# A change to a kernel

A Trainium2 kernel in raw Bass. Each change is traced through the code before it is run; then its result is given, and at the end why.

## The inputs

From the reference program:

~~~python
kernel_name = 'mk_seq_preln_d1_jaxref_r8_724a04'
_drawn_inputs = setup_inputs
def setup_inputs(seed: int=0):
    np.random.seed(seed)
    _w = jnp.asarray
    def _L0_attn_setup():
        import jax, jax.numpy as jnp
        import numpy as np
        B, S, D, H = (4, 1024, 128, 16)
        HD = D // H
        def elu_feature_map(x):
            return jax.nn.elu(x) + 1.0
        key = jax.random.key(seed)
        k1, k2, k3 = jax.random.split(key, 3)
        x = jax.random.normal(k1, (B, S, D), dtype=jnp.float32)
        w_qkv = jax.random.normal(k2, (3 * D, D), dtype=jnp.float32) * D ** (-0.5)
        w_out = jax.random.normal(k3, (D, D), dtype=jnp.float32) * D ** (-0.5)
        return {'x': x, 'w_qkv': w_qkv, 'w_out': w_out}
    _L0_attn_in = _L0_attn_setup()
    def _L0_ffn_setup():
        import jax, jax.numpy as jnp
        import numpy as np
        import math
        B, S, H, I, E = (4, 256, 128, 512, 8)
        TOP_K = 2
        CAPACITY_FACTOR = 1.25
        key = jax.random.key(seed)
        k1, k2, k3, k4, k5 = jax.random.split(key, 5)
        x = jax.random.normal(k1, (B, S, H), dtype=jnp.float32)
        W_router = jax.random.normal(k2, (E, H), dtype=jnp.float32) * (1.0 / math.sqrt(H))
        b_router = jnp.zeros((E,), dtype=jnp.float32)
        experts_inter = jax.random.normal(k3, (E, H, I), dtype=jnp.float32) * 0.02
        experts_out = jax.random.normal(k4, (E, I, H), dtype=jnp.float32) * 0.02
        return {'x': x, 'W_router': W_router, 'b_router': b_router, 'experts_inter': experts_inter, 'experts_out': experts_out}
    _L0_ffn_in = _L0_ffn_setup()
    _d = {'L0_attn_x': _L0_attn_in['x'], 'L0_attn_w_qkv': _L0_attn_in['w_qkv'], 'L0_attn_w_out': _L0_attn_in['w_out'], 'L0_ffn_W_router': _L0_ffn_in['W_router'], 'L0_ffn_b_router': _L0_ffn_in['b_router'], 'L0_ffn_experts_inter': _L0_ffn_in['experts_inter'], 'L0_ffn_experts_out': _L0_ffn_in['experts_out']}
    _x0 = _d['L0_attn_x']
    _d['L0_attn_x'] = jax.random.normal(jax.random.fold_in(jax.random.key(seed), 1), (8, 1024, 128), dtype=_x0.dtype)
    del _x0
    return _d
def setup_inputs(seed=0):
    import zlib
    import numpy as np
    out = dict(_drawn_inputs(seed))
    spreads = {'L0_ffn_b_router': (0.0, 0.8)}
    factors = {'L0_ffn_experts_inter': 2.682}
    for name, (base, spread) in spreads.items():
        noise = np.random.default_rng([zlib.crc32(name.encode()), seed]).standard_normal(out[name].shape)
        drawn = base * np.exp(spread * noise) if base else spread * noise
        out[name] = jnp.asarray(drawn.astype(out[name].dtype))
    for name, factor in factors.items():
        out[name] = (out[name] * factor).astype(out[name].dtype)
    return out
~~~

## The kernel

This version passes the check below. Parts that the changes do not touch are left out, as marked.

~~~python
from contextlib import ExitStack
import concourse.bass as bass
from concourse import mybir
F32 = mybir.dt.float32
BF16 = mybir.dt.bfloat16
I32 = mybir.dt.int32
U32 = mybir.dt.uint32
ALU = mybir.AluOpType
ACT = mybir.ActivationFunctionType
AX = mybir.AxisListType
P = 128
HEADS = 16
TOP = 2
LN_EPS = 1e-5
NORM_MIN = 1e-6
ON_QUEUE = 16
# ... lines 17 to 19 left out
        self.n, self.u, self.half = n, parity, half
# ... lines 21 to 28 left out
def wait(eng, sem, value, most=None):
    if isinstance(value, int):
        if most is not None:
            value = min(value, most)
        if value <= 0:
            return
    eng.wait_ge(sem, value)
class Chain:
    def __init__(self, eng, sem, per):
        self.eng, self.sem, self.per = eng, sem, per
    def begin(self, b):
        self.base, self.j = b.n * self.per, 0
    def link(self, ins):
        self.j += 1
        assert self.j <= self.per
        ins.then_inc(self.sem, 1)
        self.eng.wait_ge(self.sem, self.base + self.j)
    def end(self):
        assert self.j == self.per, (self.j, self.per)
def moe_layer(nc, x, w_qkv, w_out, w_router, b_router, w_inter, w_exp_out, out):
    NB, S, D = x.shape
    E, _, I = w_inter.shape
    TILES = S // P
    CH = 2
    TC = TILES // CH
# ... lines 54 to 59 left out
    PAY = D + E + 1
# ... lines 61 to 68 left out
    with ExitStack() as ctx:
        def sb(name, shape, dt=F32):
            return ctx.enter_context(nc.sbuf_tensor(name, shape, dt))
        def sem(name):
            return ctx.enter_context(nc.semaphore(name))
        bank = [ctx.enter_context(nc.psum_tensor(f"bank{i}", [P, 512], F32)) for i in range(8)]
        ident = sb("ident", [P, P])
        ident_bf = sb("ident_bf", [P, P], BF16)
        before = sb("before", [P, P], BF16)
# ... lines 78 to 80 left out
        number_e = sb("number_e", [P, TILES, E])
        base_e = sb("base_e", [P, TILES, E])
        bias_e = sb("bias_e", [P, E])
        w_raw = sb("w_raw", [P, 4, P])
# ... lines 85 to 90 stand in the diff
        st2 = sb("st2", [P, TILES, 6])
        ln1 = sb("ln1", [P, 10, TILES])
        ln2 = sb("ln2", [P, 2, 10, TILES])
        xn = sb("xn", [P, 2, TILES, D + 1])
# ... lines 95 to 104 left out
        on = sb("on", [P, CH, 512])
        ot = sb("ot", [P, CH, 512])
        x1 = sb("x1", [P, 2, TILES, D])
        pay = sb("pay", [P, 2, TILES, PAY])
        x1t = sb("x1t", [P, CH, 512])
        logit = sb("logit", [P, TILES, E])
        top_val = sb("top_val", [P, TILES, 8])
        top_idx = sb("top_idx", [P, TILES, 8], U32)
# ... lines 113 to 119 stand in the diff
        over = sb("over", [P, TILES, E])
        place = sb("place", [P, TILES, E])
        place_k = sb("place_k", [P, TOP, TILES, E])
        mask_bf = sb("mask_bf", [P, TILES, E], BF16)
        seen = sb("seen", [P, E], F32)
        seen_bf = sb("seen_bf", [P, E], BF16)
        choice = sb("choice", [P, TOP, TILES])
        spot = sb("spot", [P, 2, TOP, TILES], I32)
        rows = sb("rows", [P, 2, ET, PAY])
        w1 = sb("w1", [P, 2, I])
        w2 = sb("w2", [P, 2, IB, D])
        rt_t = sb("rt_t", [P, 2, PAIR * P])
        hid = sb("hid", [P, 2, IB, PAIR * P])
        yo = sb("yo", [P, 2, ET, D])
        w_in, wr_in = sem("w_in"), sem("wr_in")
        x_in = [sem(f"x_in{u}") for u in range(2)]
# ... lines 136 to 143 stand in the diff
        k_relu, q_relu, k_exp, q_exp = (sem(s) for s in ("k_relu", "q_relu", "k_exp", "q_exp"))
        phik_ready, phiq_ready = sem("phik_ready"), sem("phiq_ready")
        g_half, g_made, g_kept, g_turned, gt_kept, kv_made, kvn_ready = (
            sem(s) for s in ("g_half", "g_made", "g_kept", "g_turned", "gt_kept", "kv_made", "kvn_ready"))
        o_made, o_chain, o_ready = sem("o_made"), sem("o_chain"), sem("o_ready")
        o_turned = [sem(f"o_turned{c}") for c in range(CH)]
        ot_ready = [sem(f"ot_ready{c}") for c in range(CH)]
        y_made, x1_ready = sem("y_made"), sem("x1_ready")
        x1_stored = [sem(f"x1_stored{u}") for u in range(2)]
        b_chain, var2, ln2_log, root2, ln2_ready, pay_x = (
            sem(s) for s in ("b_chain", "var2", "ln2_log", "root2", "ln2_ready", "pay_x"))
        x1_turned = [sem(f"x1_turned{c}") for c in range(CH)]
# ... lines 156 to 162 stand in the diff
        rows_in = [sem(f"rows_in{u}") for u in range(2)]
        w1_in = [sem(f"w1_in{u}") for u in range(2)]
        w2_in = [sem(f"w2_in{u}") for u in range(2)]
        r_turned, rt_ready, h_made, h_act, h_dve, e_made, yo_ready = (
            sem(s) for s in ("r_turned", "rt_ready", "h_made", "h_act", "h_dve", "e_made", "yo_ready"))
        added = [sem(f"added{u}") for u in range(2)]
        b_t0, b_t1, b_k, b_q, b_g, b_o0, b_o1, b_y = bank
        o_bank = [b_o0, b_o1]
        b_t = [b_t0, b_t1]
        GT0, KV0 = 160, 320
        POS0 = TILES * E
        LOOP = (3, 7)
        def run(eng, step):
            for t in range(-1, LOOP[0]):
                step(Seq.fixed(t) if t >= 0 else None, t)
# ... lines 178 to 191 stand in the diff
                pair([Seq(i * 2, 0, i), Seq(i * 2 + 1, 1, i)])
        def run_experts(eng, expert):
            run_pairs(eng, lambda pair: [expert(e) for e in pair])
        block = ctx.enter_context(nc.Block())
        @block.sync
        def _(sp):
            def load_x(b):
                wait(sp, x_in[b.u], b.half * ON_QUEUE)
                sp.dma_start(xs[:, b.n].rearrange("p t d -> p (t d)"), x_v[b.n]).then_inc(x_in[b.u], ON_QUEUE)
            load_x(Seq.fixed(0))
            sp.dma_start(w_raw[:, 0:3, :], w_qkv.rearrange("(c p) d -> p c d", p=P)).then_inc(w_in, ON_QUEUE)
            sp.dma_start(w_raw[:, 3, :], w_out).then_inc(w_in, ON_QUEUE)
            sp.dma_start(wr_raw[:], w_router).then_inc(w_in, ON_QUEUE)
            sp.dma_start(bias_e[:], b_router.rearrange("(a e) -> a e", a=1).to_broadcast([P, E])).then_inc(wr_in, ON_QUEUE)
            load_x(Seq.fixed(1))
            sp.wait_ge(empty_set, 2)
            for e in range(E):
                sp.dma_start(places_v[e], empty[:].rearrange("p t c -> p (t c)")).then_inc(empty_stored, ON_QUEUE)
# ... lines 210 to 212 left out
            def load_expert(e):
                wait(sp, e_made, (e.half - 1) * 2 * NCH + (e.u + 1) * NCH)
                wait(sp, added[e.u], e.half * ET * ON_QUEUE)
                sp.dma_start(rows[:, e.u].rearrange("p t c -> p (t c)"), places_v[e.n]).then_inc(rows_in[e.u], ON_QUEUE)
                sp.dma_start(w1[:, e.u], w_inter[e.n]).then_inc(w1_in[e.u], ON_QUEUE)
                sp.dma_start(w2[:, e.u], w2_v[e.n]).then_inc(w2_in[e.u], ON_QUEUE)
            with sp.Fori(0, NB // 2) as i:
                for u in range(2):
                    sp.wait_ge(x1_ready, (i * 2 + u) * CH + CH)
                    sp.dma_start(out_v[i * 2 + u], x1[:, u].rearrange("p t d -> p (t d)")).then_inc(x1_stored[u], ON_QUEUE)
            for u in range(2):
                sp.wait_ge(sent[u], NB // 2 * TILES * TOP * ON_QUEUE)
# ... lines 225 to 230 left out
        def _(pool):
            g = nc.gpsimd
            g.memset(ident[:], 0.0).then_inc(const_z, 1)
            g.memset(before[:], 1.0).then_inc(const_z, 1)
# ... lines 235 to 240 stand in the diff
            g.affine_select(out=before[:], in_=before[:], compare_op=ALU.is_gt, fill=0.0, base=0,
                            pattern=[[1, P]], channel_multiplier=-1).then_inc(const_done, 1)
            g.affine_select(out=head_mask[:], in_=head_mask[:], compare_op=ALU.is_ge, fill=0.0, base=0,
# ... lines 244 to 247 left out
            g.affine_select(out=head_mask[:], in_=head_mask[:], compare_op=ALU.is_ge, fill=0.0, base=HD - 1,
                            pattern=[[HD, HEADS], [0, HD]], channel_multiplier=-1).then_inc(const_done, 1)
            g.affine_select(out=head_sel[:], in_=head_sel[:], compare_op=ALU.is_ge, fill=0.0, base=HD - 1,
                            pattern=[[HD, HEADS]], channel_multiplier=-1).then_inc(const_done, 1)
            g.iota(number_e[:], pattern=[[0, TILES], [1, E]], base=0, channel_multiplier=0,
                   allow_small_or_imprecise_dtypes=True).then_inc(const_done, 1)
            g.iota(base_e[:], pattern=[[0, TILES], [CAP, E]], base=int(FAR), channel_multiplier=0,
                   allow_small_or_imprecise_dtypes=True).then_inc(const_done, 1)
            for u in range(2):
                g.iota(pay[:, u, :, D + E].bitcast(I32), pattern=[[1, TILES]], base=(u - 2) * S,
                       channel_multiplier=TILES).then_inc(payload_ids, 1)
            def send(b):
                for t in range(TILES):
# ... lines 261 to 266 stand in the diff
                            out=places, out_offset=bass.IndirectOffsetOnAxis(ap=spot[:, b.u, k, t:t + 1], axis=0),
                            in_=pay[:, b.u, t, :], in_offset=None, bounds_check=E * CAP - 1,
                            oob_is_err=False).then_inc(sent[b.u], ON_QUEUE)
            with pool.Fori(0, NB // 2) as i:
                for u in range(2):
                    send(Seq(i * 2 + u, u, i))
            def add(e):
                if e.u == 1:
                    pool.wait_ge(added[0], (e.half + 1) * (ET * ON_QUEUE))
                else:
                    pool.wait_ge(added[1], e.half * (ET * ON_QUEUE))
                for m in range(NCH):
                    for stored in x1_stored:
                        pool.wait_ge(stored, NB // 2 * ON_QUEUE)
                    pool.wait_ge(yo_ready, e.n * NCH + (m + 1))
                    pool.sem_inc(pool_going, 1)
                    for k in range(PAIR):
                        t = m * PAIR + k
                        g.indirect_dma_start(
                            out=out_rows,
                            out_offset=bass.IndirectOffsetOnAxis(ap=rows[:, e.u, t, D + E:PAY].bitcast(I32), axis=0),
                            in_=yo[:, e.u, t, :], in_offset=None, bounds_check=NB * S - 1, oob_is_err=False,
                            compute_op=ALU.add).then_inc(added[e.u], ON_QUEUE)
            run_experts(pool, add)
            for u in range(2):
                pool.wait_ge(added[u], E // 2 * ET * ON_QUEUE)
# ... lines 293 to 309 stand in the diff
                def make_kv():
                    pe.wait_ge(gt_kept, bb.n + 1)
                    mm(b_g[:, KV0:KV0 + P], gt_sb[:], w_t[:, 2, :], start=True, stop=True).then_inc(kv_made, 1)
                def make_kq(c):
                    pe.wait_ge(xt_ready[c], a.n + 1)
                    wait(pe, phik_ready, a.n * CH + c)
                    for k in range(TC):
                        ins = mm(b_k[:, k * P:(k + 1) * P], xt[:, c, k * P:(k + 1) * P], w_t[:, 1, :],
                                 start=True, stop=True)
                    ins.then_inc(k_made, 1)
# ... lines 320 to 327 stand in the diff
                    for j in range(TILES):
                        m = mask_bf[:, j:j + 1, :]
                        if j < TILES - 1:
                            mm(pos[:, j + 1:, :], ident_bf[:], m.to_broadcast([P, TILES - 1 - j, E]),
                               start=False, stop=False)
                        ins = mm(pos, before[:], m.to_broadcast([P, TILES, E]), start=False, stop=(j == TILES - 1))
                    ins.then_inc(pos_made, 1)
                def make_o(c):
                    if c == 0:
                        pe.wait_ge(kvn_ready, bb.n + 1)
                        pe.wait_ge(phiq_ready, bb.n * CH + CH)
                    wait(pe, o_ready, bb.n * CH + c)
                    for k in range(TC):
                        ins = mm(o_bank[k // 2][:, (k % 2) * 256:(k % 2) * 256 + ON],
                                 phiqt[:, bb.u, c, k * P:(k + 1) * P], kvn[:], start=True, stop=True)
                    ins.then_inc(o_made, 1)
                def make_g(c):
                    pe.wait_ge(phik_ready, a.n * CH + (c + 1))
                    if c == 0:
                        wait(pe, kvn_ready, a.n)
                    for k in range(TC):
                        ins = mm(b_g[:, 0:D + 1], phik[:, c, k * P:(k + 1) * P], xn[:, a.u, c * TC + k, :],
                                 start=(c == 0 and k == 0), stop=(c == 1 and k == TC - 1))
                    ins.then_inc(g_made if c else g_half, 1)
# ... lines 352 to 372 stand in the diff
                        ins = mm(b_y[:, k * P:(k + 1) * P], ot[:, c, k * P:(k + 1) * P], w_t[:, 3, :],
                                 start=True, stop=True)
                    ins.then_inc(y_made, 1)
# ... lines 376 to 383 stand in the diff
                                 start=True, stop=True)
                    if c == 1:
                        ins.then_inc(logits_made, 1)
                if a:
                    turn_x(0)
                    turn_x(1)
                if bb:
# ... lines 391 to 425 stand in the diff
                def turn_rows(m):
                    if m == 0:
                        pe.wait_ge(rows_in[e.u], (e.half + 1) * ON_QUEUE)
                    wait(pe, rt_ready, e.n * NCH + (m - 1))
# ... lines 430 to 433 left out
                def hidden(m):
                    if m == 0:
                        pe.wait_ge(w1_in[e.u], (e.half + 1) * ON_QUEUE)
# ... lines 437 to 465 left out
                expert_out(m)
            run_pairs(pe, pair)
        @block.scalar
# ... lines 469 to 475 stand in the diff
                    nc.scalar.copy(xt[:, c, :], b_t[c][:]).then_inc(xt_ready[c], 1)
                def exps_kq(c):
                    for made, relu, ready, src, dst in (
                            (k_made, k_relu, phik_ready, b_k, kx), (q_made, q_relu, phiq_ready, b_q, qx)):
                        act.wait_ge(made, a.n * CH + (c + 1))
                        wait(act, ready, (a.n - 1) * CH + (c + 1))
                        f(dst[:, c, :], src[:], ACT.Relu, scale=-1.0).then_inc(relu, 1)
                    for relu, done, dst in ((k_relu, k_exp, kx), (q_relu, q_exp, qx)):
                        act.wait_ge(relu, a.n * CH + (c + 1))
                        f(dst[:, c, :], dst[:, c, :], ACT.Exp, scale=-1.0).then_inc(done, 1)
                def keep_ot(c):
                    act.wait_ge(o_turned[c], bb.n + 1)
                    wait(act, y_made, (bb.n - 1) * CH + (c + 1))
                    nc.scalar.copy(ot[:, c, :], b_t[c][:]).then_inc(ot_ready[c], 1)
                def keep_x1t(c):
                    act.wait_ge(x1_turned[c], c_.n + 1)
                    wait(act, logits_made, c_.n)
                    nc.scalar.copy(x1t[:, c, :], b_t[c][:]).then_inc(x1t_ready[c], 1)
                def rough_root(s, ln, var, log, root):
                    act.wait_ge(var, s.n + 1)
# ... lines 496 to 501 stand in the diff
                        wait(act, sent[c_.u], c_.half * (TILES * TOP * ON_QUEUE))
                    for j in tiles:
                        ins = f(pay[:, c_.u, j, 0:D], x1[:, c_.u, j, :], ACT.Identity,
                                bias=ln2[:, c_.u, 9, j:j + 1], scale=ln2[:, c_.u, 8, j:j + 1])
                    if tiles[-1] == TILES - 1:
                        ins.then_inc(pay_x, 1)
                if a:
                    keep_xt(0)
# ... lines 510 to 520 stand in the diff
                    act.wait_ge(g_made, a.n + 1)
                    wait(act, kvn_ready, a.n)
                    nc.scalar.copy(g_sb[:], b_g[:, 0:D + 1]).then_inc(g_kept, 1)
# ... lines 524 to 541 stand in the diff
                for m in range(NCH):
                    v = (e.u * NCH + m) % 2
                    act.wait_ge(r_turned, e.n * NCH + (m + 1))
                    wait(act, h_made, e.n * NCH + (m - 1))
                    nc.scalar.copy(rt_t[:, v, :], bank[v][:, 0:PAIR * P]).then_inc(rt_ready, 1)
                    act.wait_ge(h_made, e.n * NCH + (m + 1))
                    wait(act, e_made, e.n * NCH + (m - 1))
# ... lines 549 to 551 left out
        def _(dve):
            v = nc.vector
            v.memset(empty[:], 0.0).then_inc(empty_set, 1)
            dve.wait_ge(empty_set, 1)
            v.memset(empty[:, :, D + E].bitcast(I32), NB * S).then_inc(empty_set, 1)
            v.memset(xn[:, :, :, D:D + 1], 1.0)
# ... lines 558 to 564 stand in the diff
                ch.link(v.tensor_tensor(ln[:, 3, :], st[:, :, 2], st[:, :, 5], ALU.add))
                v.tensor_scalar(ln[:, 2, :], ln[:, 0, :], 0.5, None, ALU.mult)
                ch.link(v.tensor_tensor(ln[:, 1, :], ln[:, 1, :], ln[:, 1, :], ALU.mult))
                ch.link(v.scalar_tensor_tensor(out=ln[:, 3, :], in0=ln[:, 1, :], scalar=D / 4.0, in1=ln[:, 3, :],
                                               op0=ALU.mult, op1=ALU.add))
                v.tensor_scalar(ln[:, 4, :], ln[:, 3, :], 1.0 / D, LN_EPS, ALU.mult, ALU.add).then_inc(var, 1)
            def newton(ch, ln):
                ch.link(v.tensor_tensor(ln[:, 7, :], ln[:, 6, :], ln[:, 6, :], ALU.mult))
                ch.link(v.scalar_tensor_tensor(out=ln[:, 7, :], in0=ln[:, 7, :], scalar=-0.5, in1=ln[:, 4, :],
                                               op0=ALU.mult, op1=ALU.mult))
# ... lines 575 to 581 stand in the diff
                    for h in range(2):
                        src = o_bank[h][:].rearrange("p (k n) -> p k n", n=256)[:, :, D:ON]
                        ins = v.tensor_scalar(nrm[:, c, h * 2 * HEADS:(h + 1) * 2 * HEADS].rearrange("p (k n) -> p k n", k=2),
                                              src, NORM_MIN, None, ALU.max)
                    och.link(ins)
                    och.link(v.reciprocal(rnrm[:, c, :], nrm[:, c, :]))
                    for h in range(2):
                        src = o_bank[h][:].rearrange("p (k n) -> p k n", n=256)[:, :, 0:D]
                        r = rnrm[:, c, h * 2 * HEADS:(h + 1) * 2 * HEADS].rearrange("p (k h a) -> p k h a", k=2, a=1)
                        ins = v.tensor_tensor(
                            on[:, c, h * 256:(h + 1) * 256].rearrange("p (k h j) -> p k h j", k=2, j=HD),
                            src.rearrange("p k (h j) -> p k h j", j=HD), r.to_broadcast([P, 2, HEADS, HD]), ALU.mult)
                    ins.then_inc(o_ready, 1)
                def feature_map(c):
                    dve.wait_ge(k_exp, a.n * CH + (c + 1))
                    wait(dve, g_made if c else g_half, a.n)
                    v.scalar_tensor_tensor(out=phik[:, c, :], in0=b_k[:], scalar=0.0, in1=kx[:, c, :],
                                           op0=ALU.max, op1=ALU.add).then_inc(phik_ready, 1)
                    dve.wait_ge(q_exp, a.n * CH + (c + 1))
                    wait(dve, o_made, (a.n - 1) * CH)
                    v.scalar_tensor_tensor(out=phiqt[:, a.u, c, :], in0=b_q[:], scalar=0.0, in1=qx[:, c, :],
                                           op0=ALU.max, op1=ALU.add).then_inc(phiq_ready, 1)
                def mask_kv():
                    dve.wait_ge(kv_made, bb.n + 1)
                    wait(dve, o_made, bb.n * CH)
                    v.tensor_tensor(kvn[:, 0:D], b_g[:, KV0:KV0 + P], head_mask[:].rearrange("p h j -> p (h j)"),
                                    ALU.mult)
                    v.tensor_scalar(kvn[:, D:ON], head_sel[:], g_sb[:, D:D + 1], None, ALU.mult).then_inc(kvn_ready, 1)
                def residual(c):
                    dve.wait_ge(y_made, bb.n * CH + (c + 1))
                    if c == 0:
                        wait(dve, x1_stored[bb.u], bb.half * ON_QUEUE)
                        wait(dve, pay_x, bb.n - 1)
                    half = x1[:, bb.u, c * TC:(c + 1) * TC, :]
                    v.tensor_tensor(half, b_y[:].rearrange("p (t d) -> p t d", d=D),
                                    xs[:, bb.n, c * TC:(c + 1) * TC, :], ALU.add).then_inc(x1_ready, 1)
                    dve.wait_ge(x1_ready, bb.n * CH + (c + 1))
                    for k in range(TC):
                        ins = v.bn_stats(st2[:, c * TC + k, :], half[:, k, :])
# ... lines 621 to 653 stand in the diff
                    v.tensor_tensor(expo[:], logit[:], top_val[:, :, 0:1].to_broadcast([P, TILES, E]),
                                    ALU.subtract).then_inc(shifted, 1)
                    for k in range(TILES):
# ... lines 657 to 695 stand in the diff
                    nch.begin(n_)
                    dve.wait_ge(x_in[n_.u], (n_.half + 1) * ON_QUEUE)
                    for k in range(TILES):
                        ins = v.bn_stats(st1[:, k, :], xs[:, n_.n, k, :])
# ... lines 700 to 737 stand in the diff
                    w = (e.u * NCH + m) % 2
                    dve.wait_ge(h_made, e.n * NCH + (m + 1))
                    wait(dve, e_made, e.n * NCH + (m - 1))
# ... lines 741 to 743 left out
                    if m == 0:
                        wait(dve, added[e.u], e.half * (ET * ON_QUEUE))
# ... lines 746 to 772 left out
~~~

## The check

Each version is built for the chip and then run in the instruction-level simulator with its race detector on. The run must end, and the outputs must be finite and agree with the reference within bounds. A version can fail by a data race, a semaphore race, a deadlock, NaN or inf, wrong values, a read of memory that it has not written, or a refusal by the build. The simulator fills memory that was never written with NaN and refuses most reads of bytes that still belong to an earlier tile.

## Change 1, to the kernel above

~~~diff
--- before.py
+++ after.py
@@ -85,6 +85,8 @@
         wr_raw = sb("wr_raw", [E, P])
         w_t = sb("w_t", [P, 4, P])
         wr_t = sb("wr_t", [P, E])
+        ones_f = sb("ones_f", [P, P])
+        wr_sum = sb("wr_sum", [P, E])
         empty = sb("empty", [P, ET, PAY])
         xs = sb("xs", [P, NB, TILES, D])
         st1 = sb("st1", [P, TILES, 6])
@@ -113,7 +115,8 @@
         expo = sb("expo", [P, TILES, E])
         total = sb("total", [P, 2, TILES])
         weight = sb("weight", [P, TILES, E])
-        chosen = sb("chosen", [P, 2, TOP, TILES, E])
+        chosen = sb("chosen", [P, TOP, TILES, E])
+        offset = sb("offset", [P, TILES, E])
         either = sb("either", [P, TILES, E])
         taken = sb("taken", [P, E])
         base_m = sb("base_m", [P, TILES, E])
@@ -136,8 +139,10 @@
         const_z, const_done, payload_ids = sem("const_z"), sem("const_done"), sem("payload_ids")
         empty_set, empty_stored = sem("empty_set"), sem("empty_stored")
         ones_set = sem("ones_set")
+        wr_summed, wr_sum_kept = sem("wr_summed"), sem("wr_sum_kept")
         w_turned, w_kept = sem("w_turned"), sem("w_kept")
-        n_chain, var1, ln1_log, root1, xn_ready = (sem(s) for s in ("n_chain", "var1", "ln1_log", "root1", "xn_ready"))
+        n_chain, var1, ln1_log, root1, ln1_ready, xn_ready = (
+            sem(s) for s in ("n_chain", "var1", "ln1_log", "root1", "ln1_ready", "xn_ready"))
         x_turned = [sem(f"x_turned{c}") for c in range(CH)]
         xt_ready = [sem(f"xt_ready{c}") for c in range(CH)]
         k_made, q_made = sem("k_made"), sem("q_made")
@@ -156,7 +161,7 @@
         x1t_ready = [sem(f"x1t_ready{c}") for c in range(CH)]
         logits_made, logits_kept, c_chain, shifted, exps, mask_ready = (
             sem(s) for s in ("logits_made", "logits_kept", "c_chain", "shifted", "exps", "mask_ready"))
-        d_chain, places_read = sem("d_chain"), sem("places_read")
+        d_chain, places_read, offset_chain = sem("d_chain"), sem("places_read"), sem("offset_chain")
         pool_going = sem("pool_going")
         pos_made, spots_ready = sem("pos_made"), sem("spots_ready")
         sent = [sem(f"sent{u}") for u in range(2)]
@@ -178,14 +183,14 @@
             with eng.Fori(0, (LOOP[1] - LOOP[0]) // 2) as i:
                 for k in range(2):
                     step(Seq(i * 2 + (LOOP[0] + k), (LOOP[0] + k) % 2, i + (LOOP[0] + k) // 2), LOOP[0] + k)
-            for t in range(LOOP[1], NB + 3):
+            for t in range(LOOP[1], NB + 2):
                 step(Seq.fixed(t), t)
         def stages(b, t):
             def at(k):
                 if not 0 <= t - k < NB:
                     return None
                 return Seq.fixed(t - k) if b is None else b.shift(-k)
-            return at(-1), at(0), at(1), at(2), at(3)
+            return at(-1), at(0), at(1), at(2)
         def run_pairs(eng, pair):
             pair([Seq.fixed(0), Seq.fixed(1)])
             with eng.Fori(1, E // 2) as i:
@@ -235,6 +240,7 @@
             g.memset(head_mask[:], 1.0).then_inc(const_z, 1)
             g.memset(head_sel[:], 1.0).then_inc(const_z, 1)
             g.memset(ones_bf[:], 1.0).then_inc(const_done, 1)
+            g.memset(ones_f[:], 1.0).then_inc(const_done, 1)
             pool.wait_ge(const_z, 4)
             g.affine_select(out=ident[:], in_=ident[:], compare_op=ALU.not_equal, fill=1.0, base=0,
                             pattern=[[-1, P]], channel_multiplier=1).then_inc(const_done, 1)
@@ -261,6 +267,7 @@
                     for k in range(TOP):
                         if t == 0 and k == 0:
                             pool.wait_ge(empty_stored, E * ON_QUEUE)
+                            pool.wait_ge(pay_x, b.n + 1)
                             pool.wait_ge(spots_ready, b.n + 1)
                             pool.sem_inc(pool_going, 1)
                         g.indirect_dma_start(
@@ -293,17 +300,17 @@
         @block.tensor
         def _(pe):
             mm, turn = nc.tensor.matmul, nc.tensor.transpose
-            pe.wait_ge(const_done, 7)
+            pe.wait_ge(const_done, 8)
             pe.wait_ge(w_in, 3 * ON_QUEUE)
             for c in range(4):
                 turn(b_t0[:, c * P:(c + 1) * P], w_raw[:, c, :], ident[:])
             turn(b_t1[:, 0:E], wr_raw[:], ident[0:E, 0:E]).then_inc(w_turned, 1)
             def step(b, t):
-                n_, a, bb, c_, d_ = stages(b, t)
+                n_, a, bb, c_ = stages(b, t)
                 def turn_x(c):
                     if c == 0:
                         pe.wait_ge(xn_ready, a.n + 1)
-                    wait(pe, x1t_ready[c], a.n - 2)
+                    wait(pe, ot_ready[c], a.n - 1)
                     for k in range(TC):
                         ins = turn(b_t[c][:, k * P:(k + 1) * P], xn[:, a.u, c * TC + k, 0:D], ident[:])
                     ins.then_inc(x_turned[c], 1)
@@ -320,8 +327,7 @@
                     wait(pe, phiq_ready, a.n * CH + c)
                     mm(b_q[:], w_t[:, 0, :], xt[:, c, :], start=True, stop=True).then_inc(q_made, 1)
                 def positions():
-                    pe.wait_ge(mask_ready, d_.n + 1)
-                    wait(pe, x1_ready, (d_.n + 2) * CH, NB * CH)
+                    pe.wait_ge(mask_ready, c_.n + 1)
                     pos = b_y[:, POS0:2 * POS0].rearrange("p (t e) -> p t e", e=E)
                     mm(pos, ones_bf[:], seen_bf[:].rearrange("p (a e) -> p a e", a=1).to_broadcast([P, TILES, E]),
                        start=True, stop=False)
@@ -352,21 +358,20 @@
                 def turn_o(c):
                     pe.wait_ge(o_ready, bb.n * CH + (c + 1))
                     wait(pe, xt_ready[c], bb.n + 2, NB)
+                    wait(pe, x1t_ready[c], bb.n)
                     for k in range(TC):
                         ins = turn(b_t[c][:, k * P:(k + 1) * P], on[:, c, k * P:(k + 1) * P], ident[:])
                     ins.then_inc(o_turned[c], 1)
                 def turn_x1(c):
-                    if c == 0:
-                        pe.wait_ge(pay_x, c_.n + 1)
-                    wait(pe, ot_ready[c], c_.n + 2, NB)
-                    for k in range(TC):
-                        ins = turn(b_t[c][:, k * P:(k + 1) * P], pay[:, c_.u, c * TC + k, 0:D], ident[:])
+                    pe.wait_ge(x1_ready, c_.n * CH + CH)
+                    wait(pe, xt_ready[c], c_.n + 3, NB)
+                    for k in range(TC):
+                        ins = turn(b_t[c][:, k * P:(k + 1) * P], x1[:, c_.u, c * TC + k, :], ident[:])
                     ins.then_inc(x1_turned[c], 1)
                 def make_y(c):
                     pe.wait_ge(ot_ready[c], bb.n + 1)
                     if c == 0:
-                        wait(pe, logits_kept, bb.n - 1)
-                        wait(pe, places_read, bb.n - 1)
+                        wait(pe, places_read, bb.n)
                     else:
                         pe.wait_ge(x1_ready, bb.n * CH + 1)
                     for k in range(TC):
@@ -376,8 +381,8 @@
                 def route(c):
                     pe.wait_ge(x1t_ready[c], c_.n + 1)
                     if c == 0:
-                        wait(pe, x1_ready, (c_.n + 2) * CH, NB * CH)
-                        wait(pe, places_read, c_.n)
+                        pe.wait_ge(x1_ready, c_.n * CH + CH)
+                        pe.wait_ge(wr_sum_kept, 1)
                     for k in range(TC):
                         j = c * TC + k
                         ins = mm(b_y[:, j * E:(j + 1) * E], x1t[:, c, k * P:(k + 1) * P], wr_t[:],
@@ -391,35 +396,33 @@
                     make_kv()
                 if a:
                     make_kq(0)
-                if d_:
-                    positions()
-                if bb:
-                    make_o(0)
-                if a:
-                    make_kq(1)
-                    make_g(0)
-                if bb:
-                    make_o(1)
-                    turn_o(0)
-                if a:
-                    make_g(1)
-                if bb:
-                    turn_o(1)
                 if c_:
                     turn_x1(0)
-                if bb:
-                    make_y(0)
-                if c_:
                     turn_x1(1)
                 if bb:
-                    make_y(1)
+                    make_o(0)
                 if c_:
                     route(0)
                     route(1)
                 if a:
+                    make_kq(1)
+                    make_g(0)
+                if bb:
+                    make_o(1)
+                    turn_o(0)
+                if a:
+                    make_g(1)
+                if c_:
+                    positions()
+                if bb:
+                    turn_o(1)
+                    make_y(0)
+                    make_y(1)
+                if a:
                     pe.wait_ge(g_kept, a.n + 1)
                     turn(b_g[:, GT0:GT0 + P], g_sb[:, 0:D], ident[:]).then_inc(g_turned, 1)
             pe.wait_ge(w_kept, 1)
+            mm(b_y[:, 0:E], ones_f[:], wr_t[:], start=True, stop=True).then_inc(wr_summed, 1)
             run(pe, step)
             pe.wait_ge(spots_ready, NB)
             def expert(e):
@@ -469,7 +472,7 @@
         def _(act):
             f = nc.scalar.activation
             def step(b, t):
-                n_, a, bb, c_, d_ = stages(b, t)
+                n_, a, bb, c_ = stages(b, t)
                 def keep_xt(c):
                     act.wait_ge(x_turned[c], a.n + 1)
                     wait(act, q_made, (a.n - 1) * CH + (c + 1))
@@ -496,6 +499,15 @@
                     f(ln[:, 5, :], ln[:, 4, :], ACT.Ln).then_inc(log, 1)
                     act.wait_ge(log, s.n + 1)
                     f(ln[:, 6, :], ln[:, 5, :], ACT.Exp, scale=-0.5).then_inc(root, 1)
+                def first_norm(tiles):
+                    if tiles[0] == 0:
+                        act.wait_ge(ln1_ready, n_.n + 1)
+                        wait(act, g_made, n_.n - 1)
+                    for j in tiles:
+                        ins = f(xn[:, n_.u, j, 0:D], xs[:, n_.n, j, :], ACT.Identity,
+                                bias=ln1[:, 9, j:j + 1], scale=ln1[:, 8, j:j + 1])
+                    if tiles[-1] == TILES - 1:
+                        ins.then_inc(xn_ready, 1)
                 def payload(tiles):
                     if tiles[0] == 0:
                         act.wait_ge(ln2_ready, c_.n + 1)
@@ -510,11 +522,17 @@
                     keep_xt(1)
                     exps_kq(0)
                 if c_:
+                    keep_x1t(0)
+                    keep_x1t(1)
                     payload(range(0, TC))
                 if a:
                     exps_kq(1)
                 if c_:
+                    act.wait_ge(shifted, c_.n + 1)
+                    f(expo[:], expo[:], ACT.Exp).then_inc(exps, 1)
                     payload(range(TC, TILES))
+                if n_:
+                    rough_root(n_, ln1, var1, ln1_log, root1)
                 if bb:
                     keep_ot(0)
                 if a:
@@ -524,18 +542,12 @@
                 if bb:
                     keep_ot(1)
                 if n_:
-                    rough_root(n_, ln1, var1, ln1_log, root1)
-                if c_:
-                    keep_x1t(0)
-                    keep_x1t(1)
-                if bb:
-                    rough_root(bb, ln2[:, bb.u], var2, ln2_log, root2)
+                    first_norm(range(0, TILES))
                 if a:
                     act.wait_ge(g_turned, a.n + 1)
                     nc.scalar.copy(gt_sb[:], b_g[:, GT0:GT0 + P]).then_inc(gt_kept, 1)
-                if c_:
-                    act.wait_ge(shifted, c_.n + 1)
-                    f(expo[:], expo[:], ACT.Exp).then_inc(exps, 1)
+                if bb:
+                    rough_root(bb, ln2[:, bb.u], var2, ln2_log, root2)
             nc.scalar.preload_act_table_set("natural_log_exp_and_others")
             run(act, step)
             def expert(e):
@@ -558,7 +570,7 @@
             v.memset(seen[:], 0.0)
             v.memset(seen_bf[:], 0.0).then_inc(ones_set, 1)
             nch, bch, och = Chain(dve, n_chain, 7), Chain(dve, b_chain, 7), Chain(dve, o_chain, 2 * CH)
-            cch, dch = Chain(dve, c_chain, 8), Chain(dve, d_chain, 4)
+            cch, dch, fch = Chain(dve, c_chain, 8), Chain(dve, d_chain, 4), Chain(dve, offset_chain, 2)
             def spread(ch, st, ln, var):
                 v.tensor_tensor(ln[:, 0, :], st[:, :, 1], st[:, :, 4], ALU.add)
                 v.tensor_tensor(ln[:, 1, :], st[:, :, 1], st[:, :, 4], ALU.subtract)
@@ -575,7 +587,7 @@
                 ch.link(v.scalar_tensor_tensor(out=ln[:, 8, :], in0=ln[:, 7, :], scalar=1.5, in1=ln[:, 6, :],
                                                op0=ALU.add, op1=ALU.mult))
             def step(b, t):
-                n_, a, bb, c_, d_ = stages(b, t)
+                n_, a, bb, c_ = stages(b, t)
                 def normalise_o(c):
                     dve.wait_ge(o_made, bb.n * CH + (c + 1))
                     wait(dve, o_turned[c], bb.n)
@@ -621,33 +633,31 @@
                     if c == 1:
                         bch.link(ins)
                         spread(bch, st2, ln2[:, bb.u], var2)
-                def scale_and_shift():
-                    dve.wait_ge(root2, bb.n + 1)
-                    ln = ln2[:, bb.u]
-                    newton(bch, ln)
-                    bch.end()
+                def scale_and_shift(s, ch, ln, root, ready):
+                    dve.wait_ge(root, s.n + 1)
+                    newton(ch, ln)
+                    ch.end()
                     v.scalar_tensor_tensor(out=ln[:, 9, :], in0=ln[:, 2, :], scalar=-1.0, in1=ln[:, 8, :],
-                                           op0=ALU.mult, op1=ALU.mult).then_inc(ln2_ready, 1)
-                def first_norm():
-                    dve.wait_ge(root1, n_.n + 1)
-                    newton(nch, ln1)
-                    nch.end()
-                    wait(dve, g_made, n_.n - 1)
-                    for k in range(TILES):
-                        ins = v.tensor_scalar(xn[:, n_.u, k, 0:D], xs[:, n_.n, k, :], ln1[:, 2, k:k + 1],
-                                              ln1[:, 8, k:k + 1], ALU.subtract, ALU.mult)
-                    ins.then_inc(xn_ready, 1)
+                                           op0=ALU.mult, op1=ALU.mult).then_inc(ready, 1)
+                def bcast_e(m):
+                    return m[:].rearrange("p (a e) -> p a e", a=1).to_broadcast([P, TILES, E])
                 def wide(m):
                     return m.rearrange("p (t a) -> p t a", a=1).to_broadcast([P, TILES, E])
+                def router_offset():
+                    ln = ln2[:, bb.u]
+                    dve.wait_ge(ln2_ready, bb.n + 1)
+                    fch.begin(bb)
+                    fch.link(v.tensor_tensor(offset[:], wide(ln[:, 9, :]), bcast_e(wr_sum), ALU.mult))
+                    fch.link(v.tensor_tensor(offset[:], offset[:], bcast_e(bias_e), ALU.add))
+                    fch.end()
                 def choose():
                     cch.begin(c_)
                     dve.wait_ge(logits_made, c_.n + 1)
                     v.tensor_tensor(logit[:], b_y[:, 0:TILES * E].rearrange("p (t e) -> p t e", e=E),
-                                    bias_e[:].rearrange("p (a e) -> p a e", a=1).to_broadcast([P, TILES, E]),
-                                    ALU.add).then_inc(logits_kept, 1)
+                                    wide(ln2[:, c_.u, 8, :]), ALU.mult).then_inc(logits_kept, 1)
                     dve.wait_ge(logits_kept, c_.n + 1)
-                    v.tensor_scalar(pay[:, c_.u, :, D + E].bitcast(I32), pay[:, c_.u, :, D + E].bitcast(I32),
-                                    2 * S, None, ALU.add)
+                    cch.link(v.tensor_tensor(logit[:], logit[:], offset[:], ALU.add))
+                    v.tensor_copy(seen_bf[:], seen[:])
                     for k in range(TILES):
                         ins = v.max(top_val[:, k, :], logit[:, k, :])
                     cch.link(ins)
@@ -657,39 +667,42 @@
                         ins = v.max_index(top_idx[:, k, :], top_val[:, k, :], logit[:, k, :])
                     cch.link(ins)
                     for k in range(TOP):
-                        ins = v.tensor_tensor(chosen[:, c_.u, k], number_e[:],
+                        ins = v.tensor_tensor(chosen[:, k], number_e[:],
                                               top_idx[:, :, k:k + 1].to_broadcast([P, TILES, E]), ALU.is_equal)
                     cch.link(ins)
-                    v.tensor_tensor(either[:], chosen[:, c_.u, 0], chosen[:, c_.u, 1], ALU.add)
+                    v.tensor_tensor(either[:], chosen[:, 0], chosen[:, 1], ALU.add)
                 def weigh():
                     dve.wait_ge(exps, c_.n + 1)
                     cch.link(v.tensor_reduce(total[:, 0, :], expo[:], AX.X, ALU.add))
                     cch.link(v.reciprocal(total[:, 1, :], total[:, 0, :]))
                     cch.link(v.tensor_tensor(weight[:], expo[:], wide(total[:, 1, :]), ALU.mult))
                     wait(dve, pos_made, c_.n)
-                    cch.link(v.scalar_tensor_tensor(out=mask_bf[:], in0=weight[:], scalar=0.0, in1=either[:],
-                                                    op0=ALU.is_gt, op1=ALU.mult))
-                    v.tensor_copy(seen_bf[:], seen[:]).then_inc(mask_ready, 1)
+                    v.scalar_tensor_tensor(out=mask_bf[:], in0=weight[:], scalar=0.0, in1=either[:],
+                                           op0=ALU.is_gt, op1=ALU.mult).then_inc(mask_ready, 1)
+                    dve.wait_ge(mask_ready, c_.n + 1)
+                    wait(dve, sent[c_.u], c_.half * (TILES * TOP * ON_QUEUE))
+                    v.tensor_scalar(pay[:, c_.u, :, D + E].bitcast(I32), pay[:, c_.u, :, D + E].bitcast(I32),
+                                    2 * S, None, ALU.add)
                     v.tensor_copy(pay[:, c_.u, :, D:D + E], weight[:])
                     v.tensor_reduce(taken[:], mask_bf[:].rearrange("p t e -> p e t"), AX.X, ALU.add)
                     cch.link(v.scalar_tensor_tensor(out=base_m[:], in0=mask_bf[:], scalar=-FAR, in1=base_e[:],
                                                     op0=ALU.mult, op1=ALU.add))
                     cch.end()
                 def find_places():
-                    dch.begin(d_)
-                    dve.wait_ge(pos_made, d_.n + 1)
+                    dch.begin(c_)
+                    dve.wait_ge(pos_made, c_.n + 1)
                     pos = b_y[:, POS0:2 * POS0].rearrange("p (t e) -> p t e", e=E)
                     v.tensor_tensor(seen[:], seen[:], taken[:], ALU.add)
                     dch.link(v.tensor_scalar(over[:], pos, float(CAP), FAR, ALU.is_ge, ALU.mult))
                     v.tensor_tensor(place[:], pos, base_m[:], ALU.add).then_inc(places_read, 1)
-                    dve.wait_ge(places_read, d_.n + 1)
+                    dve.wait_ge(places_read, c_.n + 1)
                     dch.link(v.tensor_tensor(place[:], place[:], over[:], ALU.add))
                     dch.link(v.tensor_tensor(
-                        place_k[:].rearrange("p k t e -> p k (t e)"), chosen[:, d_.u].rearrange("p k t e -> p k (t e)"),
+                        place_k[:].rearrange("p k t e -> p k (t e)"), chosen[:].rearrange("p k t e -> p k (t e)"),
                         place[:].rearrange("p (a t) e -> p a (t e)", a=1).to_broadcast([P, TOP, TILES * E]), ALU.mult))
                     dch.link(v.tensor_reduce(choice[:], place_k[:], AX.X, ALU.add))
                     dch.end()
-                    v.tensor_copy(spot[:, d_.u], choice[:]).then_inc(spots_ready, 1)
+                    v.tensor_copy(spot[:, c_.u], choice[:]).then_inc(spots_ready, 1)
                 if bb:
                     mask_kv()
                 if n_:
@@ -700,38 +713,39 @@
                     nch.link(ins)
                 if a:
                     feature_map(0)
+                if n_:
+                    spread(nch, st1, ln1, var1)
                 if bb:
                     och.begin(bb)
                     normalise_o(0)
-                if d_:
+                if c_:
+                    choose()
+                if a:
+                    feature_map(1)
+                if c_:
+                    weigh()
+                if bb:
+                    normalise_o(1)
+                if c_:
                     find_places()
-                if a:
-                    feature_map(1)
-                if bb:
-                    normalise_o(1)
                 if n_:
-                    spread(nch, st1, ln1, var1)
+                    scale_and_shift(n_, nch, ln1, root1, ln1_ready)
                 if bb:
                     bch.begin(bb)
                     residual(0)
-                if n_:
-                    first_norm()
-                if bb:
                     residual(1)
-                if c_:
-                    choose()
-                if bb:
-                    scale_and_shift()
-                if c_:
-                    weigh()
+                    scale_and_shift(bb, bch, ln2[:, bb.u], root2, ln2_ready)
+                    router_offset()
             dve.wait_ge(w_turned, 1)
             v.tensor_copy(w_t[:].rearrange("p c d -> p (c d)"), b_t0[:])
             v.tensor_copy(wr_t[:], b_t1[:, 0:E])
-            dve.wait_ge(const_done, 7)
+            dve.wait_ge(const_done, 8)
             dve.wait_ge(wr_in, ON_QUEUE)
             dve.wait_ge(payload_ids, 2)
             dve.wait_ge(ones_set, 1)
             v.tensor_copy(ident_bf[:], ident[:]).then_inc(w_kept, 1)
+            dve.wait_ge(wr_summed, 1)
+            v.tensor_copy(wr_sum[:], b_y[:, 0:E]).then_inc(wr_sum_kept, 1)
             run(dve, step)
             def expert(e):
                 for m in range(NCH):
~~~

### Trace

1. Hunks in order.
 - Buffers: adds `ones_f`, `wr_sum`, `offset`; `chosen` loses its parity axis.
 - Semaphores: adds `wr_summed`, `wr_sum_kept`, `ln1_ready`, `offset_chain`.
 - Pipeline: four stages instead of five, last step t = NB+1.
 - Pool: memset of `ones_f`, and `send` waits on `pay_x`.
 - PE: `const_done` 8; changed waits in `turn_x`, `positions`, `turn_o`, `turn_x1`, `make_y`, `route`; `turn_x1` reads `x1`; new order; a prologue matmul into `b_y`.
 - ACT: `first_norm` arrives; `keep_x1t`, exp and roots move.
 - DVE: `scale_and_shift` generalised, `router_offset` added, `choose`/`weigh`/`find_places` all on `c_`, new order.

2. Setup counts. Printed `const_done` increments were ones_bf, ident, before, head_mask, head_sel, number_e and base_e, seven; `ones_f` makes eight, and both waits ask 8. The space change per partition is +512 +32 +256 −512 bytes, which is small.

3. `wr_sum`. PE waits `w_kept`, then runs `mm(b_y[:, 0:E], ones_f[:], wr_t[:])`: K=128, M=128, N=8, giving the sum over d on every partition. DVE waits `wr_summed` and copies. Does anything overwrite `b_y` first? `make_y(0)` at t=1 does not wait on `wr_sum_kept`. It waits `ot_ready[0]`, which follows `o_turned`, which follows `o_ready`, incremented by DVE after the copy in its FIFO queue. `route` waits `wr_sum_kept` directly. Ordered.

4. Algebra. Row 8 is s and row 9 is −mean·s. The logits are now s·(x1·w) + row9·sum(w) + bias, the same as normalising first. `xn = Identity(ln1[8]*x + ln1[9])` equals the old (x−mean)·s. `choose` takes one PSUM input and one SBUF input; the offset operations use fp32 SBUF broadcasts. All legal.

5. Chain lengths. `cch`: offset add, max, max_index, chosen, reduce, reciprocal, weight, base_m, which is 8 as declared. `mask_bf` dropped its link but is followed by `dve.wait_ge(mask_ready, c_.n + 1)` before `taken` and `base_m`. `fch` has 2, `dch` 4; `nch` and `bch` keep the same links with `ch.end()` inside `scale_and_shift`.

6. Banks `b_t[c]`. PE order per step is turn_x(a), turn_x1(c_), turn_o(bb). At t=4: a=4, bb=3, c_=2.
 - turn_x waits `ot_ready` ≥ 3, and bb=2 of t=3 gives 3.
 - turn_x1 waits `xt_ready` ≥ 5, which a=4 gives.
 - turn_o waits `x1t_ready` ≥ 3, which c_=2 gives, and `xt_ready` ≥ 5.
 In the rolled steps t=3..6 the unclamped c_.n+3 reaches 7 ≤ 8. At t=8 there is no a: turn_x1 follows turn_o of t=7, and PE already waited `ot_ready` for both c in `make_y`. No overwrite.

7. Bank `b_y`. Order per step is route, positions, y0, y1. Route waits `x1_ready` ≥ 2(c_+1), so the last residual has read y. Positions wait `mask_ready`, which DVE raises after reading the logits. y0 waits `places_read` ≥ bb.n = c_.n+1, after both reads of `pos`; y1 waits `x1_ready` ≥ 2bb+1. The `start=True` in positions clears written-bits over the whole bank, as the Trainium skill's PSUM page says, but no other group is open there and its accumulation runs contiguously.

8. `x1` now has PE as a reader. Does residual(n) overwrite `x1[u]` before turn_x1(n−2) has read it? Residual waits `y_made` for n, issued on PE after the previous step's turn_x1; the TensorE page says matmuls complete in program order. ACT's reader is covered by `pay_x` ≥ n−1, the store by `x1_stored`. Closed.

9. `ln1`, single copy. ACT reads rows 8 and 9 in `first_norm`. DVE rewrites them after `root1` of the next batch, which ACT raises after `first_norm` in FIFO order. The next spread touches rows 0 to 4, and ACT's read of row 4 preceded `root1`, already awaited. `ln2[u]` is reused two batches later behind `pay_x`.

10. `xn` written by ACT. It waits `g_made` ≥ n−1, so batch n−2's readers are finished. `xs` arrival is carried by DVE's `x_in` wait through `ln1_ready`; the ones column was memset earlier on DVE and is carried by the same increment.

11. `seen_bf`, `offset`, `chosen`. `seen_bf` is copied in choose; its PE reader for n−1 ended at the `pos_made` awaited in find_places. `seen` holds counts through n−1 there, as positions needs. `mask_ready` comes after that copy with several links between. `offset` is written at step end for bb and read next step when that batch is c_; first write t=1, first read t=2. `chosen` is consumed in the same step.

12. `pay` and `spot`. DVE now waits `sent[c_.u]` ≥ half·TILES·TOP·16 before ids, weights and later `spot`. ACT has its own same-valued wait. Pool reads after both `pay_x` and `spots_ready`. For n=0 the ids go from (u−2)S to uS. For n=2 the wait is one full group, and no later group of that parity can be in flight.

13. Deadlock, middle step by hand. PE turn_x, make_kv, kq0 use previous-step results and `xt`. turn_x1 uses old `x1`, and o0 old phi. Route needs `x1t`: ACT reaches it after exps(0), which needs only kq0. kq1 needs feature_map(0), which sits before choose. DVE normalise_o(0) needs o0; choose needs route; both are already issued on PE. kq1, g0 and o1 proceed. ACT exps(1) needs kq1, feature_map(1) follows, then g1. ACT exp needs `shifted`, raised before; weigh follows; positions need `mask_ready`. normalise_o(1) needs o1, find_places needs `pos_made`. ACT `rough_root(n_)` needs the early spread; keep_ot(0) needs turn_o0. turn_o1, keep_ot(1), y0 follow; `ln1_ready` precedes residual; y1 follows residual(0). The g turn, gt copy, `root2` and router_offset close the step. No cycle.

14. Ends. At t=−1 only n_ exists: spread, root, scale, first_norm. At t=9 only c_=7: turn_x1, route, choose, exp, positions, find_places, giving `spots_ready` = 8 for the expert phase. PE has awaited `x1t_ready` for both `b_t` banks by then.

15. Weighing. No fault follows from the printed lines. The riskiest access is PE reading `x1` in turn_x1, closed by residual's `y_made` wait. Left-out lines and a near-tie in routing from the new rounding order remain small risks. The forecast is a pass.

Verdict before the run: it passes the check (chance of passing: 88 in 100).

### Result

The version passed the check.

## Why change 1 passed

A near version failed with a data race:

~~~text
RaceCondition: Single-core race (core 0)
READ(pay) without proper synchronization with prior op WRITE(pay) which is Activation instruction #76, but this READ is only synchronized with Activation instructions through #75. The current op is SDMA packets on SWDGE queue 0 (qPoolDynamic) engines 0,1,2,3,4,5,6,7,8,9,10,11,12,13,14,15 (#8 on engine 0).
Prior Instruction I-1920 : ACT Activation out=[dt.float32@pay_set+548:[[2192, 128], [1, 128]]] in=[dt.float32@x1_set+512:[[2048, 128], [1, 128]], dt.float32@ln2_set+76:[[160, 128], [1, 1]], dt.float32@ln2_set+68:[[160, 128], [1, 1]], 0] func=ActivationFunctionType.Identity 
[cut]
~~~

From that version to this one:

~~~diff
--- before.py
+++ after.py
@@ -268,4 +268,5 @@
                         if t == 0 and k == 0:
                             pool.wait_ge(empty_stored, E * ON_QUEUE)
+                            pool.wait_ge(pay_x, b.n + 1)
                             pool.wait_ge(spots_ready, b.n + 1)
                             pool.sem_inc(pool_going, 1)
@@ -570,5 +571,5 @@
             v.memset(seen_bf[:], 0.0).then_inc(ones_set, 1)
             nch, bch, och = Chain(dve, n_chain, 7), Chain(dve, b_chain, 7), Chain(dve, o_chain, 2 * CH)
-            cch, dch, fch = Chain(dve, c_chain, 9), Chain(dve, d_chain, 4), Chain(dve, offset_chain, 2)
+            cch, dch, fch = Chain(dve, c_chain, 8), Chain(dve, d_chain, 4), Chain(dve, offset_chain, 2)
             def spread(ch, st, ln, var):
                 v.tensor_tensor(ln[:, 0, :], st[:, :, 1], st[:, :, 4], ALU.add)
@@ -657,6 +658,5 @@
                     dve.wait_ge(logits_kept, c_.n + 1)
                     cch.link(v.tensor_tensor(logit[:], logit[:], offset[:], ALU.add))
-                    v.tensor_scalar(pay[:, c_.u, :, D + E].bitcast(I32), pay[:, c_.u, :, D + E].bitcast(I32),
-                                    2 * S, None, ALU.add)
+                    v.tensor_copy(seen_bf[:], seen[:])
                     for k in range(TILES):
                         ins = v.max(top_val[:, k, :], logit[:, k, :])
@@ -678,7 +678,10 @@
                     cch.link(v.tensor_tensor(weight[:], expo[:], wide(total[:, 1, :]), ALU.mult))
                     wait(dve, pos_made, c_.n)
-                    cch.link(v.scalar_tensor_tensor(out=mask_bf[:], in0=weight[:], scalar=0.0, in1=either[:],
-                                                    op0=ALU.is_gt, op1=ALU.mult))
-                    v.tensor_copy(seen_bf[:], seen[:]).then_inc(mask_ready, 1)
+                    v.scalar_tensor_tensor(out=mask_bf[:], in0=weight[:], scalar=0.0, in1=either[:],
+                                           op0=ALU.is_gt, op1=ALU.mult).then_inc(mask_ready, 1)
+                    dve.wait_ge(mask_ready, c_.n + 1)
+                    wait(dve, sent[c_.u], c_.half * (TILES * TOP * ON_QUEUE))
+                    v.tensor_scalar(pay[:, c_.u, :, D + E].bitcast(I32), pay[:, c_.u, :, D + E].bitcast(I32),
+                                    2 * S, None, ALU.add)
                     v.tensor_copy(pay[:, c_.u, :, D:D + E], weight[:])
                     v.tensor_reduce(taken[:], mask_bf[:].rearrange("p t e -> p e t"), AX.X, ALU.add)
~~~

The place most likely to break was Pool's read of `pay`. Before the change `turn_x1` ran `pe.wait_ge(pay_x, c_.n + 1)` and transposed `pay`, so logits, places and finally `spots_ready` all came after ACT's payload. Now `turn_x1` reads `x1`; `spots_ready` no longer implies `pay_x`. The added `pool.wait_ge(pay_x, b.n + 1)` restores that order.

The near version lacks this line, and its message fits. Read as element offsets, `pay_set+548` is 4·137, `x1_set+512` is 4·128, and `ln2_set+76` and `+68` are 72+4 and 64+4: u=0, j=4, the first activation of `payload(range(TC, TILES))`. ACT issues the `Exp` with `exps` just before it, and `weigh` waits on `exps`; so the indirect DMA's ordering reaches likely that `Exp` (#75) and stops short of #76.

The same diff gives DVE's id update its own `sent` wait. The old path through `pay_x` had carried that order too; the message does not name that pair, so a race there alone is not run.

The rule, from the message and in line with the architecture page: engines run independently, so a read needs a wait that covers the write itself.

On a chip. No chip run of this version is shown, and a pass in the simulator leaves that open.

The trace in hindsight. Step 12 decided it: "Pool reads after both `pay_x` and `spots_ready`" and DVE's `sent` wait close the two orders that the removed PE wait used to carry. It does not say that `turn_x1` had supplied them, and step 15 ranks the `x1` read as riskiest instead of `pay`; the near version failed on `pay`. Recounted: `const_done` 8, `cch` 8, `xt_ready` 5 at t=4, and the last step t=9 all hold. The pass settles, for the simulator, the no-cycle finding of step 13 and the doubts in step 15 about left-out lines and near-ties in routing.

To carry over. When a consumer is switched to another source buffer, list the later readers of the old buffer that were ordered only through that consumer's wait, and check that each is now ordered after the producer's last write itself.
